# A change to a kernel

A Trainium2 kernel in raw Bass. Each change is traced through the code before it is run; then its result is given, and at the end why.

## The inputs

From the reference program:

~~~python
kernel_name = 'mk_gnn_ffn_d2_gnn_r16_cf9c41'
~~~

The reference program's inputs, by name, type and shape:

~~~text
x: float32 [625, 768]
src: int32 [10000]
dst: int32 [10000]
edge_type_34: int32 [10000]
L0_gnn_W1: float32 [768, 768]
L0_gnn_a_src1: float32 [8, 96]
L0_gnn_a_dst1: float32 [8, 96]
L0_gnn_b1: float32 [768]
L0_gnn_W2: float32 [768, 768]
L0_gnn_a_src2: float32 [1, 768]
L0_gnn_a_dst2: float32 [1, 768]
L0_gnn_b2: float32 [768]
L0_ffn_v_w: float32 [768]
L0_ffn_v_b: float32 []
L0_ffn_gate_w: float32 [768, 8]
L0_ffn_gate_b: float32 [8]
L0_ffn_w1: float32 [8, 768, 192]
L0_ffn_b1: float32 [8, 192]
L0_ffn_w2: float32 [8, 192, 768]
L0_ffn_b2: float32 [8, 768]
L0_ffn_out_w: float32 [2, 768]
L0_ffn_out_b: float32 [768]
L0_ffn_bk_scale: float32 [768]
L1_gnn_W_rel: float32 [34, 768, 768]
L1_gnn_W_root: float32 [768, 768]
L1_gnn_b_rgcn: float32 [768]
L1_gnn_W_gcn: float32 [768, 768]
L1_gnn_b_gcn: float32 [768]
L1_ffn_Wr: float32 [768, 8]
L1_ffn_w1: float32 [8, 768, 192]
L1_ffn_w3: float32 [8, 768, 192]
L1_ffn_w2: float32 [8, 192, 768]
L1_ffn_s1: float32 [768, 192]
L1_ffn_s3: float32 [768, 192]
L1_ffn_s2: float32 [192, 768]
~~~

## The kernel

This version passes the check below. Parts that the changes do not touch are left out, as marked.

~~~python
import concourse.bass as bass
from concourse import mybir
from contextlib import ExitStack, contextmanager
N, D = 625, 768
P = 125
T = N // P
K = D // 128
EDGES = 10000
EP = 125
ET = EDGES // EP
REL = 34
HEADS, HC = 8, D // 8
# ... lines 13 to 16 left out
BC = 25
GT = EDGES // T // 128 + 2
GE = GT * 128
AHEAD = 8
RT = 2
MORE = -(-N // 128) - RT
LIST = 1000
# ... lines 24 to 41 stand in the diff
    ("turn4", [0, 2, 2, 1]), ("relations", [REL + EXTRA, REL, REL + EXTRA, REL]),
    ("messages", [2, 1, 1, 1]), ("gcn_sum", [1, 2, 2, 1]), ("gcn_w", [0, 0, 2, 3]),
# ... lines 44 to 48 left out
ITEMS = [(None, t) for t in range(SH)] + [(e, j) for e in range(NE) for j in range(RT)] + [(MORE_OF, 0)]
OWN = SH + NE * RT + 1
LISTS_AT = [None, None, SH, SH + 1]
RANKS_FROM = SH
# ... lines 53 to 64 left out
def ranked(n):
    k, rest = divmod(n - RANKS_FROM, 2)
    return k if rest == 0 and 0 <= k < NE else None
def at(i, b, per, more=0):
# ... lines 69 to 71 left out
BEFORE, _n = {}, [0, 0, 0, 0]
for _name, _jobs in STAGES:
    BEFORE[_name] = list(_n)
    _n = [a + b for a, b in zip(_n, _jobs)]
# ... lines 76 to 83 stand in the diff
GROUPS2 = [(0, 1), (1, 3), (3, 5)]
TURN4 = [(1, 0), (2, 0), (3, 0), (1, 1), (2, 1)]
STD_BEFORE = {1: 0, 2: 1, 3: 1 + T, 4: 1 + 2 * T}
class Track:
    def __init__(self, eng, own):
        self.eng, self.own, self.n, self.extra = eng, own, 0, None
    def __call__(self, ins):
        ins.then_inc(self.own, 1)
        self.n += 1
# ... lines 93 to 100 stand in the diff
    @contextmanager
    def turns(self, n, signals):
        start = self.n
        with self.eng.Fori(0, n) as i:
            self.extra = i * signals
            yield i
        assert self.n - start == signals, (self.n - start, signals)
        self.extra = None
        self.n = start + signals * n
def build(nc, x, src, dst, etype, w):
    f32, f32r, bf16 = mybir.dt.float32, mybir.dt.float32r, mybir.dt.bfloat16
    i32, u32, i16 = mybir.dt.int32, mybir.dt.uint32, mybir.dt.int16
    ALU, ACT, AX = mybir.AluOpType, mybir.ActivationFunctionType, mybir.AxisListType
# ... lines 114 to 126 left out
    with ctx:
        def sb(name, shape, dt=f32, where=ctx):
            return where.enter_context(nc.sbuf_tensor(name, shape, dt))
        def sem(name):
            return ctx.enter_context(nc.semaphore(name))
        x_res = sb("x_res", [P, T, D])
        xn_all = sb("xn", [128, T, D])
        xn = xn_all[0:P, :, :]
        xT = sb("xT", [128, K, N])
        counts = sb("counts", [P, T, N + REL])
        cnt = counts[:, :, 0:N]
        ident = sb("ident", [128, 128])
        ones = sb("ones", [128, 128])
# ... lines 140 to 146 left out
        t5 = sb("t5", [P, 8, T])
        dinv = sb("dinv", [P, T])
        evw = sb("evw", [EP, ET])
        dstf = sb("dstf", [EP, ET])
        zidx = sb("zidx", [EP, ET], u32)
        iota_all = sb("iota16", [128, T * 128], i16)
        iota16 = iota_all[0:P, :]
        rec = sb("rec", [EP, ET, 4])
# ... lines 155 to 161 stand in the diff
        pos = sb("pos", [P, T, REL + 1])
        poscol = sb("poscol", [P, T])
        more_n = sb("more_n", [1, 2], i32)
        rest_n = more_n[:, 1:2]
# ... lines 166 to 172 left out
        before16, ones16 = sb("before16", [P, P], bf16), sb("ones16", [P, P], bf16)
# ... lines 174 to 176 left out
        PS = ctx.enter_context(nc.psum_tensor("PS", [128, 8 * BANK], f32))
        def slot(q):
            return PS[:, q * 2 * BANK:(q + 1) * 2 * BANK]
        full = [sem(f"slot{q}_full") for q in range(4)]
        free = [sem(f"slot{q}_free") for q in range(4)]
        act_step, dve_step, pool_step = sem("act_step"), sem("dve_step"), sem("pool_step")
        consts_ready = sem("consts_ready")
# ... lines 184 to 190 stand in the diff
        h_ready, cols_ready, r_ready = sem("h_ready"), sem("cols_ready"), sem("r_ready")
        exps_ready, probs_ready, agg_taken = sem("exps_ready"), sem("probs_ready"), sem("agg_taken")
        sums_ready = sem("sums_ready")
        elu_in, elu_exp = sem("elu_in"), sem("elu_exp")
        logits_in, logits_exp = sem("logits_in"), sem("logits_exp")
        deg_ready, deg_sqrt = sem("deg_ready"), sem("deg_sqrt")
# ... lines 197 to 205 left out
        tables_ready = sem("tables_ready")
# ... lines 207 to 230 left out
        begun = sem("begun")
        out_stored = sem("out_stored")
        g = ExitStack()
        with g:
            negm = sb("negm", [P, T, N], f32, g)
# ... lines 236 to 239 left out
            al = sb("al", [P, T, 2, HEADS], f32, g)
            al_low = sb("al_low", [P, T, HEADS], f32, g)
            exp_of_one = sb("exp_of_one", [P, 1], f32, g)
            rcol = [sb(f"rcol{b}", [P, T, 2], f32, g) for b in range(2)]
            smax = sb("smax", [P, 5, T], f32, g)
# ... lines 245 to 248 left out
            smore = sb("smore", [1, 2, MANY], f32, g)
            ran = sb("ran", [P, 3, REL], f32, g)
            gcount = sb("gcount", [P, 2, T], f32, g)
            gmax = sb("gmax", [1, 1], f32, g)
            rel_row = sb("rel_row", [P, 3, REL], f32, g)
            with ExitStack() as edges:
# ... lines 255 to 267 stand in the diff
        with g:
            hT = sb("hT", [128, FK + 2, N], f32, g)
# ... lines 270 to 282 left out
            S = sb("S", [BC, BC + 2, 8], f32, g)
# ... lines 284 to 352 left out
            earlier = sb("earlier", [P, T, N], f32, g)
# ... lines 354 to 370 left out
        def extra_of(eng, m, what, first=0):
# ... lines 372 to 376 left out
        def further_tiles(eng, tile, number=rest_n, most=MANY - EXTRA):
# ... lines 378 to 380 left out
                    tile(m)
        def elu_of(t):
# ... lines 383 to 388 stand in the diff
            sp.dma_start(eint[:, 0, :], src.rearrange("(p j) -> p j", j=ET)).then_inc(ld_edges, 16)
            sp.dma_start(eint[:, 1, :], dst.rearrange("(p j) -> p j", j=ET)).then_inc(ld_edges, 16)
            sp.dma_start(eint[:, 2, :], etype.rearrange("(p j) -> p j", j=ET)).then_inc(ld_edges, 16)
            sp.dma_start(x_res[:, :, :], x.rearrange("(t p) d -> p t d", p=P)).then_inc(ld_x, 16)
# ... lines 393 to 402 left out
            sp.wait_ge(tables_ready, INV_TABLE)
            sp.dma_start(inv_dram.rearrange("(t p r) o -> p t (r o)", p=P, r=REL), inv[:, :, :]).then_inc(inv_stored, 16)
# ... lines 405 to 416 left out
            with sp.If(total > FEW):
                for n in range(FEW, MANY, FEW):
                    rows = min(FEW, MANY - n) * 128
# ... lines 420 to 531 left out
            def load_dynamic2(e, w13_signal, w2e_signal):
# ... lines 533 to 535 left out
                sp.dma_start(w2e[NE % RING][:, :, :], v2[bass.ds(e, 1)].rearrange("e p c d -> p (e c) d")).then_inc(w2e_signal, 16)
# ... lines 537 to 546 left out
            for t in range(T):
                sp.wait_ge(tile_done, t + 1)
                for first, end in ((0, EVEN), (EVEN, P)):
                    sp.dma_start(out[t * P + first:t * P + end, :], x_res[first:end, t, :]).then_inc(out_stored, 16)
            sp.wait_ge(out_stored, 32 * T)
        @block.gpsimd
# ... lines 553 to 558 stand in the diff
            step.do(pool.memset(ident[:, :], 0.0))
            step.do(pool.affine_select(out=ident[:, :], in_=ident[:, :], compare_op=ALU.not_equal, fill=1.0,
                                       base=0, pattern=[[-1, 128]], channel_multiplier=1))
            pool.sem_inc(consts_ready, 1)
# ... lines 563 to 565 left out
            step.do(pool.memset(before[:, :], 1.0))
            step.do(pool.affine_select(out=before[:, :], in_=before[:, :], compare_op=ALU.is_gt, fill=0.0,
# ... lines 568 to 580 stand in the diff
                for n in range(AHEAD):
                    pool.indirect_dma_start(evwb[:, n:n + 1], None, inv_dram,
# ... lines 583 to 585 left out
                pool.wait_ge(evw_loaded, j * (16 * AHEAD) + 16 * AHEAD)
                step(pool.tensor_copy(evw[:, bass.ds(j * AHEAD, AHEAD)], evwb[:, :]))
                pool.wait_ge(rows_loaded, j * (16 * AHEAD) + 16 * AHEAD)
                step.do(pool.tensor_copy(zidx[:, bass.ds(j * AHEAD, AHEAD)], zidxb[:, :]))
            pool.sem_inc(evw_ready, 1)
# ... lines 591 to 597 stand in the diff
                pool.sem_inc(begun, 1)
                for k in range(n):
                    pool.indirect_dma_start(edge_dram, bass.IndirectOffsetOnAxis(ap=idxb2[:, k:k + 1], axis=0), recb[:, k, :], None,
                                            bounds_check=T * GE - 1, oob_is_err=False).then_inc(rec_stored, 16)
            assert EARLY % BATCH == 0
            with step.turns(EARLY // BATCH, 2) as j:
                pool.sem_inc(begun, 1)
                scatter_records(j * BATCH, BATCH)
                pool.wait_ge(rec_stored, j * (16 * BATCH) + 16 * BATCH)
                pool.sem_inc(begun, 1)
            def gather_x(b, k, tiles=RT):
                pool.wait_ge(rows_ready, 2 * k + b + 1)
                pool.sem_inc(begun, 1)
# ... lines 611 to 659 left out
            for i in range(T):
                step(pool.affine_select(out=earlier[:, i, :], in_=earlier[:, i, :], compare_op=ALU.is_gt, fill=0.0,
                                        base=i * P, pattern=[[-1, N]], channel_multiplier=1))
# ... lines 663 to 687 left out
        def _(act):
            step = Track(act, act_step)
            def evict(stage, q, k, dst_ap, src_ap, signal=None):
                act.wait_ge(full[q], BEFORE[stage][q] + k + 1)
                ins = act.activation(dst_ap, src_ap, ACT.Copy)
                step.do(ins)
# ... lines 694 to 714 stand in the diff
            hv = hx[:, :, :].rearrange("p t (h c) -> p t h c", c=HC + 1)
            for t, (q, n) in enumerate(W1_SLOT):
# ... lines 717 to 722 stand in the diff
                for t in range(T):
                    for q, to, bias in ((1, e1[b], al[:, t, 0, bass.ds(h, 1)]), (2, e2[b], al_low[:, t, bass.ds(h, 1)])):
                        if t == 0:
                            act.wait_ge(full[q], h + BEFORE["heads1"][q] + 1)
# ... lines 727 to 731 left out
                    if t < T - 1:
                        ins.then_inc(exps_ready, 1)
                act.sem_inc(exps_ready, 1)
# ... lines 735 to 989 left out
        def _(dve):
            step = Track(dve, dve_step)
            do = step.do
            def tt(o, a, b, op):
                return dve.tensor_tensor(o, a, b, op)
            def ts(o, a, s1, s2, op0, op1=None):
                return dve.tensor_scalar(o, a, s1, s2, op0) if op1 is None else dve.tensor_scalar(o, a, s1, s2, op0, op1)
            def free_slot(q):
                dve.sem_inc(free[q], 1)
# ... lines 999 to 1016 left out
            def norm_tile(n, source, t):
# ... lines 1018 to 1026 left out
                dve.sem_inc(xn_ready, 1)
# ... lines 1028 to 1031 left out
            dve.wait_ge(consts_ready, 1)
            do(dve.tensor_copy(ef[:, :, :], eint[:, :, :]))
            step(dve.tensor_copy(dstf[:, :], ef[:, 1, :]))
# ... lines 1035 to 1091 stand in the diff
            do(dve.scalar_tensor_tensor(pos[:, :, 0:REL], slot(1)[0:P, 0:T * REL].rearrange("p (t r) -> p t r", t=T), 1.0,
                                        pres[:, :, :], ALU.add, ALU.mult))
# ... lines 1094 to 1105 left out
            upto = a
            do(tt(rel_row[:, 2, :], ran[:, upto, :], ran[:, 2, :], ALU.subtract))
            dve.wait_ge(consts_ready, 2)
# ... lines 1109 to 1111 left out
            do(tt(further[:, :, :], further[:, :, :], rel_row[:, 1, :].unsqueeze(1).broadcast_to([P, T, REL]), ALU.mult))
            do(tt(further[:, :, :], further[:, :, :], rel_row[:, 0, :].unsqueeze(1).broadcast_to([P, T, REL]), ALU.add))
# ... lines 1114 to 1136 stand in the diff
                for t in range(T):
                    step(dve.tensor_scalar(inlist[b][:, t, :], iota16[:, 0:RT * 128], poscol[:, t:t + 1], None, ALU.is_equal))
# ... lines 1139 to 1148 left out
            def rows(q, b, n=RT):
                L = slot(q)[:, LIST:LIST + 2 * n].rearrange("p (j c) -> p j c", c=2)
# ... lines 1151 to 1160 stand in the diff
            do(dve.reciprocal(dinv[:, :], dinv[:, :]))
            hv = hx[:, :, :].rearrange("p t (h c) -> p t h c", c=HC + 1)
# ... lines 1163 to 1165 left out
            for t in range(T):
# ... lines 1167 to 1173 left out
                for i in MASKS_WITH.get(t, ()):
                    q, n = MASK_SLOT[i]
                    dve.wait_ge(full[q], BEFORE["mask"][q] + n + 1)
                    do(ts(negm[:, i, :].rearrange("p (t c) -> p t c", c=P), psT(q)[0:P, :, 0:P], 0.0, t5[:, 6, i:i + 1],
                          ALU.is_equal, ALU.mult))
                    free_slot(q)
# ... lines 1180 to 1253 stand in the diff
                o = slot(q)[0:P, c:c + HC + 1]
                dve.wait_ge(full[q], BEFORE["last_sums"][q] + n + 1)
# ... lines 1256 to 1304 left out
            def agg2():
                for i in range(T):
                    q = (3, 0)[i % 2]
                    base = BEFORE["heads2"][q] + (1 if q == 0 else 0)
# ... lines 1309 to 1395 left out
            def spectral_steps():
# ... lines 1397 to 1451 left out
                for d in range(2):
                    X, Y = sol[:, d, 1:, :], sol[:, d, 0:BC, :]
# ... lines 1454 to 1825 left out
        def _(pe):
            def take(stage, q, k):
                n = k + BEFORE[stage][q]
                if not isinstance(n, int) or n > 0:
                    pe.wait_ge(free[q], n)
            def piece(o, c0, n):
                while n:
                    m = min(n, BANK - c0 % BANK)
# ... lines 1834 to 1887 stand in the diff
                take("w1", q, n)
                for k in range(K):
                    for side in range(2):
# ... lines 1891 to 1896 stand in the diff
                    for m in range(T):
# ... lines 1898 to 1908 left out
            def target_rows(stage, b, h, k):
                pe.wait_ge(r_ready, h + 1)
# ... lines 1911 to 2169 left out
            with pe.Else():
# ... lines 2171 to 2175 left out
                ROOTS_FIRST = 1
# ... lines 2177 to 2419 left out
~~~

## The check

Each version is built for the chip and then run in the instruction-level simulator with its race detector on. The run must end, and the outputs must be finite and agree with the reference within bounds. A version can fail by a data race, a semaphore race, a deadlock, NaN or inf, wrong values, a read of memory that it has not written, or a refusal by the build. The simulator fills memory that was never written with NaN and refuses most reads of bytes that still belong to an earlier tile.

## Change 1, to the kernel above

~~~diff
--- before.py
+++ after.py
@@ -24,18 +24,28 @@
 FIRST = REL * RT * 128
 FEW = 4
 ZRING = 11
-CIDX_TABLE, IN_ROW_TABLE, PRES_TABLE, INV_TABLE, ZROW_TABLE, EPLACE_TABLE, MORE_TABLE, EXTRA_TABLE = range(1, 9)
+CIDX_TABLE, GROUP_TABLE, PRES_TABLE, RELC_TABLE, ZROW_TABLE, INV_TABLE, MORE_TABLE, EXTRA_TABLE = range(1, 9)
 EVEN = 120
 EARLY, BATCH = ET - 2 * (REL // 2 - 1), 12
-BARE, MIXED = 1, 5
+PAIR = -(-N // 2)
+PACK = 4096
+UNPACK_BIAS = -0.488
+PK = REL + PAIR
+HOT_REL = T * 128
+HOT_DST = HOT_REL + REL
+HOT_W = HOT_REL + 352
+REGION = 2048
+ROUND = [0, 24, 56, ET]
+FOUR = 4
+assert (PACK - 1) // EP >= max(b - a for a, b in zip(ROUND, ROUND[1:])) and T * PK + PAIR <= REGION
 EXTRA = 2
 MANY = -(-EDGES * MORE // ((RT + MORE - 1) * 128 + 1))
 HALF = D // 2
 BANK = 512
 EPS = 1e-5
 STAGES = [
-    ("edges", [1, 1, 1, 1]), ("turn1", [2, 2, 1, 1]), ("ranks", [0, 1, 1, 0]),
-    ("w1", [3, 2, 0, 0]), ("mask", [0, 0, 3, 2]), ("heads1", [HEADS - 1, HEADS, HEADS, HEADS]),
+    ("rows", [0, 0, 0, 1]), ("turn1", [0, 0, 3, 3]), ("relations_of", [1, 0, 0, 0]), ("ranks", [0, 1, 0, 0]),
+    ("w1", [0, 0, 3, 2]), ("mask", [3, 2, 0, 0]), ("heads1", [HEADS - 1, HEADS, HEADS, HEADS]),
     ("last_sums", [0, 2, 0, 2]), ("turn_w2", [3, 3, 2, 2]), ("heads2", [3, 2, 1, 3]),
     ("turn3", [0, 3, 2, 0]), ("route1", [0, 0, 1, 2]), ("lists", [0, 0, 2, 0]), ("inner1", [6, 6, 0, 0]),
     ("outer1", [2, 1, 1, 1]),
@@ -76,8 +86,8 @@
 GCN_SUM = [(1, 0), (2, 0), (3, 0), (0, 0), (1, 1), (2, 1)]
 GCN_W = [(3, 0), (2, 0), (3, 1), (2, 1), (3, 2)]
 TURN6 = [(0, 0), (1, 0), (0, 1), (1, 1), (2, 0)]
-W1_SLOT = [(0, 0), (1, 0), (0, 1), (1, 1), (0, 2)]
-MASK_SLOT = [(2, 0), (3, 0), (2, 1), (3, 1), (2, 2)]
+W1_SLOT = [(2, 0), (3, 0), (2, 1), (3, 1), (2, 2)]
+MASK_SLOT = [(0, 0), (1, 0), (0, 1), (1, 1), (0, 2)]
 MASKS_WITH = {1: (0, 1), 2: (2, 3), 3: (4,)}
 LAST_SUMS = [(3, 0, BANK), (1, 0, 0), (1, 1, BANK), (3, 1, 0), (3, 1, HC + 1)]
 TARGETS2 = [(1, 0), (2, 0), (1, 1)]
@@ -93,8 +103,6 @@
         return ins
     def sync(self):
         self.eng.wait_ge(self.own, self.n if self.extra is None else self.n + self.extra)
-    def but(self, last):
-        self.eng.wait_ge(self.own, self.n - last if self.extra is None else self.n - last + self.extra)
     def do(self, ins):
         self(ins)
         self.sync()
@@ -155,7 +163,7 @@
         grec = sb("grec", [128, T * GT, 4])
         grow = sb("grow", [128, T * GT], u32)
         eplace = sb("eplace", [EP, ET], u32)
-        in_row = sb("in_row", [EP, T])
+        in_row = sb("in_row", [EP, T], bf16)
         idxb2 = sb("idxb2", [EP, BATCH], u32)
         recb = sb("recb", [EP, BATCH, 4])
         crowded = sb("crowded", [1, 1], i32)
@@ -184,7 +192,8 @@
         ld_edges, ld_x, ld_gate, ld_rows = sem("ld_edges"), sem("ld_x"), sem("ld_gate"), sem("ld_rows")
         ld_w1, ld_w2 = sem("ld_w1"), sem("ld_w2")
         onehots_ready, onehots_used = sem("onehots_ready"), sem("onehots_used")
-        cnt_ready, inv_stored = sem("cnt_ready"), sem("inv_stored")
+        inv_stored = sem("inv_stored")
+        high_ready, region_free, groups_ready = sem("high_ready"), sem("region_free"), sem("groups_ready")
         evw_loaded, evw_ready = sem("evw_loaded"), sem("evw_ready")
         idx_used = sem("idx_used")
         var_ready, std_ready, xn_ready, xT_ready = sem("var_ready"), sem("std_ready"), sem("xn_ready"), sem("xT_ready")
@@ -255,13 +264,16 @@
                 iota34 = sb("iota34", [EP, REL], i16, edges)
                 eint = sb("eint", [EP, 3, ET], i32, edges)
                 ef = sb("ef", [EP, 3, ET], f32, edges)
-                hot_s = [sb(f"hot_s{b}", [EP, N], bf16, edges) for b in range(AHEAD)]
-                hot_dr = [sb(f"hot_dr{b}", [EP, N + REL], bf16, edges) for b in range(AHEAD)]
-                pres = sb("pres", [P, T, REL], f32, edges)
+                iota_tiles = sb("iota_tiles", [128, T * 128], i16, edges)
+                dst_pair = sb("dst_pair", [EP, 2, ET], f32, edges)
+                onehot = sb("onehot", [EP, AHEAD, HOT_W], bf16, edges)
+                pres = sb("pres", [P, T, REL], bf16, edges)
                 before = sb("before", [P, P], f32, edges)
                 zrow = sb("zrow", [P, T, REL], u32, edges)
                 further = sb("further", [P, T, REL], f32, edges)
                 inv = sb("inv", [P, T, REL], f32, edges)
+                limb = [sb(f"limb{n}", [P, T, PAIR], i16, edges) for n in range(3)]
+                rel_high = [sb(f"rel_high{n}", [REL, PAIR], i16, edges) for n in range(3)]
             e1 = [sb(f"e1_{b}", [P, T, N], f32, g) for b in range(2)]
             e2 = [sb(f"e2_{b}", [P, T, N], f32, g) for b in range(2)]
         g = ExitStack()
@@ -383,6 +395,18 @@
             b, t = divmod(t, T - 1)
             return e1[b][:, :, :].rearrange("p t n -> p (t n)")[:, t * D:(t + 1) * D]
         psT = lambda q: slot(q)[:, 0:T * 128].rearrange("p (t c) -> p t c", c=128)
+        def packed(n):
+            first = n % 2 * REGION
+            return PS[0:P, first:first + T * PK].rearrange("p (t c) -> p t c", c=PK)
+        def packed_relations(n):
+            first = n % 2 * REGION + T * PK
+            return PS[0:REL, first:first + PAIR]
+        scratch = e2[1][:, :, :].rearrange("p t n -> p (t n)")
+        in_group, upto_a, upto_b, tmp_g = (scratch[:, n * T * ET:(n + 1) * T * ET].rearrange("p (g j) -> p g j", g=T) for n in range(4))
+        spare = negm[:, :, :].rearrange("p t n -> p (t n)")
+        low_part = spare[:, 0:T * PAIR].rearrange("p (t c) -> p t c", c=PAIR)
+        relc = spare[0:REL, T * PAIR:(T + 2) * PAIR]
+        rel_part = spare[0:REL, (T + 2) * PAIR:(T + 3) * PAIR]
         block = ctx.enter_context(nc.Block())
         @block.sync
         def _(sp):
@@ -553,6 +577,7 @@
         def _(pool):
             step = Track(pool, pool_step)
             step(pool.iota(iota_all[:, :], [[1, T * 128]], base=0, channel_multiplier=0, allow_small_or_imprecise_dtypes=True))
+            step(pool.iota(iota_tiles[:, :], [[P, T], [1, 128]], base=0, channel_multiplier=0, allow_small_or_imprecise_dtypes=True))
             step(pool.iota(iota34[:, :], [[1, REL]], base=0, channel_multiplier=0, allow_small_or_imprecise_dtypes=True))
             step(pool.iota(rev[:, :], [[-1, NE]], base=NE, channel_multiplier=0, allow_small_or_imprecise_dtypes=True))
             step(pool.memset(ones[:, :], 1.0))
@@ -568,13 +593,47 @@
                                        base=0, pattern=[[1, P]], channel_multiplier=-1))
             step(pool.tensor_copy(before16[:, :], before[:, :]))
             step.do(pool.memset(ones16[:, :], 1.0))
+            step.do(pool.memset(xn_all[96:128, :, :], 0.0))
             pool.sem_inc(consts_ready, 1)
             step.do(pool.memset(grec[:, :, :], 0.0))
             step.do(pool.memset(rec[:, :, 3], 0.0))
             pool.sem_inc(cleared, 1)
+            pool.wait_ge(tables_ready, CIDX_TABLE)
+            for n in range(T):
+                step(pool.tensor_scalar(upto_a[:, n, :], dstf[:, :], float(n * P), None, ALU.is_ge))
+            step.sync()
+            step(pool.tensor_tensor(in_group[:, 0:T - 1, :], upto_a[:, 0:T - 1, :], upto_a[:, 1:T, :], ALU.subtract))
+            step.do(pool.tensor_copy(in_group[:, T - 1, :], upto_a[:, T - 1, :]))
+            step.do(pool.tensor_copy(upto_a, in_group))
+            n, ga, gb = 1, upto_a, upto_b
+            while n < ET:
+                step(pool.tensor_copy(gb[:, :, 0:n], ga[:, :, 0:n]))
+                step.do(pool.tensor_tensor(gb[:, :, n:ET], ga[:, :, n:ET], ga[:, :, 0:ET - n], ALU.add))
+                n, ga, gb = 2 * n, gb, ga
+            step.do(pool.tensor_copy(in_row[:, :], ga[:, :, ET - 1]))
+            pool.sem_inc(groups_ready, 1)
+            step(pool.tensor_tensor(ga, ga, in_group, ALU.subtract))
+            step.do(pool.tensor_scalar(gb, in_group, 0.0, None, ALU.mult))
+            for n in range(1, T):
+                step(pool.tensor_scalar(gb[:, n, :], in_group[:, n, :], float(n * P), None, ALU.mult))
+            step.sync()
+            for n in range(1, T):
+                step.do(pool.tensor_tensor(gb[:, 0, :], gb[:, 0, :], gb[:, n, :], ALU.add))
+            step(pool.tensor_tensor(rec[:, :, 2], dstf[:, :], gb[:, 0, :], ALU.subtract))
+            pool.wait_ge(tables_ready, GROUP_TABLE)
+            step.do(pool.tensor_tensor(ga, ga, gcount[:, 0, :].unsqueeze(2).broadcast_to([P, T, ET]), ALU.add))
+            step.do(pool.tensor_scalar(tmp_g, ga, float(GE), 1e6, ALU.is_ge, ALU.mult))
+            step.do(pool.tensor_tensor(ga, ga, tmp_g, ALU.add))
+            for n in range(1, T):
+                step(pool.tensor_scalar(ga[:, n, :], ga[:, n, :], float(n * GE), None, ALU.add))
+            step.sync()
+            step.do(pool.tensor_tensor(ga, ga, in_group, ALU.mult))
+            for n in range(1, T):
+                step.do(pool.tensor_tensor(ga[:, 0, :], ga[:, 0, :], ga[:, n, :], ALU.add))
+            step.do(pool.tensor_copy(eplace[:, :], ga[:, 0, :]))
+            pool.sem_inc(groups_ready, 1)
             pool.wait_ge(inv_stored, 16)
             pool.wait_ge(zrow_stored, 16)
-            pool.wait_ge(tables_ready, CIDX_TABLE)
             with step.turns(ET // AHEAD, 3) as j:
                 step.do(pool.tensor_copy(idxb[:, :, :], cidx[:, :, bass.ds(j * AHEAD, AHEAD)]))
                 pool.sem_inc(begun, 1)
@@ -591,7 +650,6 @@
             step(pool.tensor_copy(rec[:, :, 0], zidx[:, :]))
             step.do(pool.tensor_copy(rec[:, :, 1], evw[:, :]))
             pool.wait_ge(grec_blank, 16)
-            pool.wait_ge(tables_ready, EPLACE_TABLE)
             def scatter_records(first, n):
                 step(pool.tensor_copy(idxb2[:, 0:n], eplace[:, bass.ds(first, n)]))
                 step.do(pool.tensor_copy(recb[:, 0:n, :], rec[:, bass.ds(first, n), :]))
@@ -694,21 +752,24 @@
                 act.sem_inc(free[q], 1)
                 if signal is not None:
                     act.sem_inc(signal, 1)
-            def turn(stage):
-                for k in range(K):
-                    evict(stage, k % 4, k // 4, xT[:, k, :].rearrange("p (t c) -> p t c", c=P), psT(k % 4)[:, :, 0:P], xT_ready)
             def root(ready, k, ap_out, ap_in):
                 act.wait_ge(ready, k)
                 step.do(act.activation(ap_out, ap_in, ACT.Sqrt))
                 act.sem_inc(std_ready, 1)
             def sides(q):
                 return slot(q).rearrange("p (b c) -> p b c", c=BANK)[0:P, :, 0:HALF]
+            def unpack_high(n):
+                act.wait_ge(onehots_used, ROUND[n + 1])
+                step(act.activation(limb[n][:, :, :], packed(n)[:, :, REL:PK], ACT.Copy, bias=UNPACK_BIAS, scale=1.0 / PACK))
+                step.do(act.activation(rel_high[n][:, :], packed_relations(n), ACT.Copy, bias=UNPACK_BIAS, scale=1.0 / PACK))
+                act.sem_inc(high_ready, 1)
+            unpack_high(0)
             root(var_ready, STD_BEFORE[1] + 1, rstd[:, :], t5[:, 0, :])
-            flat = counts[:, :, :].rearrange("p t n -> p (t n)")
-            for q in range(3):
-                evict("edges", q, 0, flat[:, q * 2 * BANK:(q + 1) * 2 * BANK], slot(q)[0:P, :])
-            act.sem_inc(cnt_ready, 1)
-            turn("turn1")
+            unpack_high(1)
+            for k in range(K):
+                q = 2 + k % 2
+                evict("turn1", q, k // 2, xT[:, k, :].rearrange("p (t c) -> p t c", c=P), psT(q)[:, :, 0:P], xT_ready)
+            unpack_high(2)
             act.wait_ge(deg_ready, 1)
             step.do(act.activation(dinv[:, :], t5[:, 7, :], ACT.Sqrt))
             act.sem_inc(deg_sqrt, 1)
@@ -717,6 +778,7 @@
                 evict("w1", q, n, hv[:, t, :, 0:HC].rearrange("p (b h) c -> p b h c", b=2),
                       sides(q).rearrange("p b (h c) -> p b h c", c=HC), h_ready)
             step.do(act.activation(exp_of_one[:, :], ones[0:P, 0:1], ACT.Exp))
+            act.wait_ge(groups_ready, 2)
             def exps1(b, h):
                 if not isinstance(h, int) or h >= 2:
                     act.wait_ge(full[3], h + BEFORE["heads1"][3])
@@ -1035,57 +1097,82 @@
             step(dve.scalar_tensor_tensor(cidx[:, 1, :], ef[:, 0, :], float(REL), ef[:, 2, :], ALU.mult, ALU.add))
             do(dve.scalar_tensor_tensor(cidx[:, 0, :], ef[:, 1, :], float(REL), ef[:, 2, :], ALU.mult, ALU.add))
             dve.sem_inc(tables_ready, 1)
-            def onehots(j, b, first):
-                if not first:
-                    dve.wait_ge(onehots_used, j + b - AHEAD + 1)
-                dve.tensor_scalar(hot_s[b][:, :], iota16[:, 0:N], ef[:, 0, bass.ds(j + b, 1)], None, ALU.is_equal)
-                dve.tensor_scalar(hot_dr[b][:, 0:N], iota16[:, 0:N], ef[:, 1, bass.ds(j + b, 1)], None, ALU.is_equal)
-                dve.tensor_scalar(hot_dr[b][:, N:N + REL], iota34[:, :], ef[:, 2, bass.ds(j + b, 1)], None,
-                                  ALU.is_equal).then_inc(onehots_ready, 1)
-            for b in range(AHEAD):
-                onehots(0, b, True)
-            with dve.Fori(1, 1 + BARE) as i:
-                for b in range(AHEAD):
-                    onehots(i * AHEAD, b, False)
-            dve.wait_ge(ld_x, 16)
-            do(dve.memset(xn_all[96:128, :, :], 0.0))
+            step(ts(dst_pair[:, 1, :], ef[:, 1, :], float(PAIR), None, ALU.is_ge))
+            step.sync()
+            step(dve.scalar_tensor_tensor(dst_pair[:, 0, :], dst_pair[:, 1, :], float(-PAIR), ef[:, 1, :], ALU.mult, ALU.add))
+            step.sync()
+            do(ts(dst_pair[:, 1, :], dst_pair[:, 1, :], float(PACK - 1), 1.0, ALU.mult, ALU.add))
+            def onehots(j):
+                b = j % AHEAD
+                if b % FOUR == 0:
+                    if j >= AHEAD:
+                        dve.wait_ge(onehots_used, j + FOUR - AHEAD)
+                    tt(onehot[:, b:b + FOUR, HOT_REL:HOT_DST], iota34[:, :].unsqueeze(1).broadcast_to([EP, FOUR, REL]),
+                       ef[:, 2, j:j + FOUR].unsqueeze(2).broadcast_to([EP, FOUR, REL]), ALU.is_equal)
+                dve.tensor_scalar(onehot[:, b, 0:HOT_REL], iota_tiles[0:EP, :], ef[:, 0, j:j + 1], None, ALU.is_equal)
+                dve.tensor_scalar(onehot[:, b, HOT_DST:HOT_DST + PAIR], iota16[:, 0:PAIR], dst_pair[:, 0, j:j + 1], dst_pair[:, 1, j:j + 1],
+                                  ALU.is_equal, ALU.mult).then_inc(onehots_ready, 1)
+            def unpack_steps(n):
+                v, rv = packed(n), packed_relations(n)
+                lows, relations = counts[:, :, 0:PAIR], counts[:, :, N:N + REL]
+                if n == 2:
+                    dve.wait_ge(high_ready, 3)
+                    do(tt(relations, relations, v[:, :, 0:REL], ALU.add))
+                    yield
+                dve.wait_ge(high_ready, n + 1)
+                step(dve.scalar_tensor_tensor(lows if n == 0 else low_part, limb[n][:, :, :], float(-PACK), v[:, :, REL:PK], ALU.mult, ALU.add))
+                yield
+                step(dve.scalar_tensor_tensor(relc[:, 0:PAIR] if n == 0 else rel_part, rel_high[n][:, :], float(-PACK), rv, ALU.mult, ALU.add))
+                if n == 0:
+                    step.do(dve.tensor_copy(relations, v[:, :, 0:REL]))
+                    dve.sem_inc(region_free, 1)
+                    return
+                yield
+                if n == 1:
+                    step(tt(relations, relations, v[:, :, 0:REL], ALU.add))
+                    step(tt(rel_high[0][:, :], rel_high[0][:, :], rel_high[1][:, :], ALU.add))
+                else:
+                    step(tt(relc[:, PAIR:2 * PAIR], rel_high[0][:, :], rel_high[2][:, :], ALU.add))
+                step.sync()
+                dve.sem_inc(region_free, 1)
+                yield
+                step(tt(lows, lows, low_part, ALU.add))
+                step(tt(relc[:, 0:PAIR], relc[:, 0:PAIR], rel_part, ALU.add))
+                yield
+                if n == 1:
+                    step(tt(limb[0][:, :, :], limb[0][:, :, :], limb[1][:, :, :], ALU.add))
+                else:
+                    step(tt(counts[:, :, PAIR:N], limb[0][:, :, 0:N - PAIR], limb[2][:, :, 0:N - PAIR], ALU.add))
+                step.sync()
+            NORM_FROM = 30
+            unpack0, unpack1 = unpack_steps(0), unpack_steps(1)
             first_norm = norm_steps(1, x_res)
-            for j in range((1 + BARE) * AHEAD, (1 + BARE + MIXED) * AHEAD):
-                onehots(j - j % AHEAD, j % AHEAD, False)
-                if j % 2:
+            for j in range(ET):
+                onehots(j)
+                if j == NORM_FROM:
+                    dve.wait_ge(ld_x, 16)
+                    dve.wait_ge(consts_ready, 2)
+                if j >= NORM_FROM and j % 2:
                     next(first_norm, None)
-            for _ in first_norm:
+                if j == ET - 2 * K + AHEAD - 1:
+                    dve.wait_ge(full[3], BEFORE["rows"][3] + 1)
+                    do(dve.tensor_copy(gcount[:, :, :], slot(3)[0:P, 0:2 * BANK].rearrange("p (b c) -> p b c", c=BANK)[:, :, 0:T]))
+                    free_slot(3)
+                    dve.sem_inc(tables_ready, 1)
+                if j in range(ROUND[1] + AHEAD, ROUND[1] + AHEAD + 8, 2):
+                    next(unpack0, None)
+                if j in range(ROUND[2] + AHEAD + 2, ET, 2):
+                    next(unpack1, None)
+            for _ in unpack1:
                 pass
-            with dve.Fori(1 + BARE + MIXED, ET // AHEAD) as i:
-                for b in range(AHEAD):
-                    onehots(i * AHEAD, b, False)
-            scratch = e2[1][:, :, :].rearrange("p t n -> p (t n)")
-            in_group, upto_a, upto_b, tmp_g = (scratch[:, n * T * ET:(n + 1) * T * ET].rearrange("p (g j) -> p g j", g=T) for n in range(4))
-            for n in range(T):
-                do(ts(in_group[:, n, :], dstf[:, :], float(n * P), None, ALU.is_ge))
-                do(dve.scalar_tensor_tensor(in_group[:, n, :], dstf[:, :], float((n + 1) * P), in_group[:, n, :], ALU.is_lt, ALU.mult))
-            do(dve.tensor_copy(upto_a, in_group))
-            n, ga, gb = 1, upto_a, upto_b
-            while n < ET:
-                step(dve.tensor_copy(gb[:, :, 0:n], ga[:, :, 0:n]))
-                do(tt(gb[:, :, n:ET], ga[:, :, n:ET], ga[:, :, 0:ET - n], ALU.add))
-                n, ga, gb = 2 * n, gb, ga
-            do(dve.tensor_copy(in_row[:, :], ga[:, :, ET - 1]))
-            dve.sem_inc(tables_ready, 1)
-            dve.wait_ge(full[3], BEFORE["edges"][3] + 1)
-            flat = counts[:, :, :].rearrange("p t n -> p (t n)")
-            rest = T * (N + REL) - 6 * BANK
-            do(dve.tensor_copy(flat[:, 6 * BANK:T * (N + REL)], slot(3)[0:P, 0:rest]))
-            dve.sem_inc(cnt_ready, 1)
-            step(ts(inv[:, :, :].rearrange("p t r -> p (t r)"), slot(3)[0:P, rest:rest + T * REL], 1.0, None, ALU.max))
-            do(dve.tensor_reduce(t5[:, 7, :], slot(3)[0:P, rest:rest + T * REL].rearrange("p (t r) -> p t r", r=REL), AX.X, ALU.add))
-            free_slot(3)
-            do(ts(t5[:, 7, :], t5[:, 7, :], 1.0, None, ALU.add))
-            dve.sem_inc(deg_ready, 1)
-            dve.wait_ge(cnt_ready, 2)
+            do(dve.tensor_reduce(gmax[:, :], gcount[0:1, 1, :], AX.X, ALU.max))
+            do(dve.tensor_copy(crowded[:, :], gmax[:, :]))
+            unpack2 = unpack_steps(2)
+            next(unpack2)
             do(ts(pres[:, :, :], counts[:, :, N:N + REL], 1.0, None, ALU.min))
             dve.sem_inc(tables_ready, 1)
-            do(dve.reciprocal(inv[:, :, :], inv[:, :, :]))
+            for _ in unpack2:
+                pass
             dve.sem_inc(tables_ready, 1)
             dve.wait_ge(full[1], BEFORE["ranks"][1] + 1)
             do(dve.memset(pos[:, :, REL:REL + 1], 0.0))
@@ -1114,23 +1201,18 @@
             do(tt(further[:, :, :], further[:, :, :], pos[:, :, 0:REL], ALU.add))
             do(ts(zrow[:, :, :], further[:, :, :], 0.0, None, ALU.max))
             dve.sem_inc(tables_ready, 1)
-            dve.wait_ge(full[2], BEFORE["ranks"][2] + 1)
-            do(dve.tensor_copy(gcount[:, :, :], slot(2)[0:P, 0:2 * BANK].rearrange("p (b c) -> p b c", c=BANK)[:, :, 0:T]))
-            free_slot(2)
-            do(dve.tensor_reduce(gmax[:, :], gcount[0:1, 1, :], AX.X, ALU.max))
-            do(dve.tensor_copy(crowded[:, :], gmax[:, :]))
-            do(tt(ga, ga, in_group, ALU.subtract))
-            do(tt(ga, ga, gcount[:, 0, :].unsqueeze(2).broadcast_to([P, T, ET]), ALU.add))
-            do(ts(tmp_g, ga, float(GE), 1e6, ALU.is_ge, ALU.mult))
-            do(tt(ga, ga, tmp_g, ALU.add))
-            for n in range(1, T):
-                do(ts(ga[:, n, :], ga[:, n, :], float(n * GE), None, ALU.add))
-            do(tt(ga, ga, in_group, ALU.mult))
-            do(dve.tensor_reduce(tmp_g[:, 0, :], ga.rearrange("p g j -> p j g"), AX.X, ALU.add))
-            do(dve.tensor_copy(eplace[:, :], tmp_g[:, 0, :]))
-            do(dve.tensor_copy(rec[:, :, 2], dstf[:, :]))
-            for n in range(1, T):
-                do(dve.scalar_tensor_tensor(rec[:, :, 2], in_group[:, n, :], float(-n * P), rec[:, :, 2], ALU.mult, ALU.add))
+            dve.wait_ge(full[0], BEFORE["relations_of"][0] + 1)
+            of_target = slot(0)[0:P, 0:T * REL]
+            step(ts(inv[:, :, :].rearrange("p t r -> p (t r)"), of_target, 1.0, None, ALU.max))
+            do(dve.tensor_reduce(t5[:, 7, :], of_target.rearrange("p (t r) -> p t r", r=REL), AX.X, ALU.add))
+            free_slot(0)
+            step(dve.reciprocal(inv[:, :, :], inv[:, :, :]))
+            do(ts(t5[:, 7, :], t5[:, 7, :], 1.0, None, ALU.add))
+            dve.sem_inc(deg_ready, 1)
+            dve.sem_inc(tables_ready, 1)
+            step(dve.tensor_copy(more_n[:, 0:1], ran[0:1, upto, REL - 1:REL]))
+            do(ts(smore[:, 0, 0:1], ran[0:1, upto, REL - 1:REL], float(-EXTRA), 0.0, ALU.add, ALU.max))
+            do(dve.tensor_copy(rest_n[:, :], smore[:, 0, 0:1]))
             dve.sem_inc(tables_ready, 1)
             def in_list(r, b):
                 do(dve.tensor_copy(poscol[:, :], pos[:, :, bass.ds(r, 1)].rearrange("p t o -> p (t o)")))
@@ -1151,10 +1233,6 @@
                 do(dve.tensor_copy(node[:, 0:n], L[:, :, 0]))
                 do(dve.scalar_tensor_tensor(xrow[:, b, 0:n], L[:, :, 1], 128.0, node[:, 0:n], ALU.mult, ALU.add))
                 dve.sem_inc(rows_ready, 1)
-            step(dve.tensor_copy(more_n[:, 0:1], ran[0:1, upto, REL - 1:REL]))
-            do(ts(smore[:, 0, 0:1], ran[0:1, upto, REL - 1:REL], float(-EXTRA), 0.0, ALU.add, ALU.max))
-            do(dve.tensor_copy(rest_n[:, :], smore[:, 0, 0:1]))
-            dve.sem_inc(tables_ready, 1)
             do(ts(t5[:, 6, :], t5[:, 7, :], 1.0, -2e30, ALU.is_gt, ALU.mult))
             do(ts(t5[:, 6, :], t5[:, 6, :], 1e30, None, ALU.add))
             dve.wait_ge(deg_sqrt, 1)
@@ -1180,74 +1258,54 @@
             do(ts(al_low[:, :, :], al[:, :, 0, :], 0.2, None, ALU.mult))
             def maxima(b, h, q, k):
                 dve.wait_ge(full[q], k)
+                dve.sem_inc(begun, 1)
                 for i in range(T):
                     step(dve.tensor_tensor_reduce(e1[b][:, i, :].rearrange("p (t c) -> p t c", c=P),
                                                   negm[:, i, :].rearrange("p (t c) -> p t c", c=P), psT(q)[0:P, :, 0:P],
                                                   1.0, -3e38, ALU.add, ALU.max, smax[:, 0, i:i + 1]))
                 step.sync()
                 free_slot(q)
-            def shift_steps(b, h):
-                target = al[:, :, 1, h]
-                step(tt(smax[:, 1, :], smax[:, 0, :], target, ALU.add))
-                yield
-                step.but(1)
-                step(dve.scalar_tensor_tensor(smax[:, 2, :], smax[:, 1, :], 0.2, smax[:, 1, :], ALU.mult, ALU.max))
-                yield
-                step.but(1)
+                target = al[:, :, 1, bass.ds(h, 1)].rearrange("p t o -> p (t o)")
+                do(tt(smax[:, 1, :], smax[:, 0, :], target, ALU.add))
+                do(dve.scalar_tensor_tensor(smax[:, 2, :], smax[:, 1, :], 0.2, smax[:, 1, :], ALU.mult, ALU.max))
                 step(tt(rcol[b][:, :, 0], target, smax[:, 2, :], ALU.subtract))
-                dve.scalar_tensor_tensor(rcol[b][:, :, 1], target, 0.2, smax[:, 2, :], ALU.mult, ALU.subtract).then_inc(r_ready, 1)
-            def shift(b, h):
-                for _ in shift_steps(b, h):
-                    step.sync()
+                do(dve.scalar_tensor_tensor(rcol[b][:, :, 1], target, 0.2, smax[:, 2, :], ALU.mult, ALU.subtract))
+                dve.sem_inc(r_ready, 1)
+            def weigh(b, h):
+                for t in range(T):
+                    if isinstance(h, int):
+                        dve.wait_ge(exps_ready, h * T + t + 1)
+                    do(tt(e2[b][:, t, :], e1[b][:, t, :], e2[b][:, t, :], ALU.max))
+                    do(dve.scalar_tensor_tensor(e2[b][:, t, :], e2[b][:, t, :], 1.0, cnt[:, t, :], ALU.min, ALU.mult))
+                dve.sem_inc(probs_ready, 1)
             def head_out(b):
                 return slot(3)[0:P, b * BANK:b * BANK + T * (HC + 1)].rearrange("p (t c) -> p t c", c=HC + 1)
-            def head_sum_steps(b, h):
+            def head_sums(b, h):
                 dve.wait_ge(full[3], h + BEFORE["heads1"][3] + 2)
-                step(ts(smax[:, 3 + b, :], head_out(b)[:, :, HC], 1e-16, None, ALU.add))
-                yield
-                step.but(1)
-                dve.reciprocal(smax[:, 3 + b, :], smax[:, 3 + b, :]).then_inc(sums_ready, 1)
-            def larger(b, h, t):
-                dve.wait_ge(exps_ready, h * T + t + 1)
-                step(tt(e2[b][:, t, :], e1[b][:, t, :], e2[b][:, t, :], ALU.max))
-            def counted(b, t):
-                return dve.scalar_tensor_tensor(e2[b][:, t, :], e2[b][:, t, :], 1.0, cnt[:, t, :], ALU.min, ALU.mult)
-            def head(b, h):
-                shifts = shift_steps(1 - b, h + 1) if 0 < h < HEADS - 1 else iter(())
-                sums = head_sum_steps(b, h - 2) if h >= 2 else iter(())
-                next(shifts, None)
-                larger(b, h, 0)
-                next(shifts, None)
-                larger(b, h, 1)
-                next(shifts, None)
-                step.but(1)
-                step(counted(b, 0))
-                next(sums, None)
-                larger(b, h, 2)
-                next(sums, None)
-                step.but(1)
-                step(counted(b, 1))
-                for t in range(2, T):
-                    if t + 1 < T:
-                        larger(b, h, t + 1)
-                    step.but(1)
-                    if t + 1 < T:
-                        step(counted(b, t))
-                    else:
-                        counted(b, t).then_inc(probs_ready, 1)
-                if h + 2 < HEADS:
+                do(ts(smax[:, 3 + b, :], head_out(b)[:, :, HC], 1e-16, None, ALU.add))
+                do(dve.reciprocal(smax[:, 3 + b, :], smax[:, 3 + b, :]))
+                dve.sem_inc(sums_ready, 1)
+            def head(b, h, more):
+                if not isinstance(h, int):
+                    dve.wait_ge(exps_ready, h * T + T)
+                weigh(b, h)
+                if not (isinstance(h, int) and h == 0):
+                    head_sums(1 - b, h - 1)
+                if more:
                     maxima(b, h + 2, 0, h + 2 + BEFORE["heads1"][0])
+            HEAD_STEPS = 2 * T + T + 4 + 2
             dve.wait_ge(xT_ready, K)
             dve.wait_ge(inv_stored, 16)
             dve.wait_ge(zrow_stored, 16)
             maxima(0, 0, 3, BEFORE["heads1"][3] + 1)
-            shift(0, 0)
             maxima(1, 1, 0, BEFORE["heads1"][0] + 1)
-            shift(1, 1)
-            for h in range(HEADS):
-                head(h % 2, h)
-            for _ in head_sum_steps(0, HEADS - 2):
-                step.sync()
+            for b in range(2):
+                head(b, b, True)
+            with step.turns(HEADS // 2 - 2, 2 * HEAD_STEPS) as i:
+                for b in range(2):
+                    head(b, i * 2 + 2 + b, True)
+            for b in range(2):
+                head(b, HEADS - 2 + b, False)
             dve.wait_ge(agg_taken, HEADS - 1)
             def last_sum(t):
                 q, n, c = LAST_SUMS[t]
@@ -1834,54 +1892,64 @@
                     yield o, c0, m
                     c0, o, n = c0 + m, o + m, n - m
             pe.wait_ge(consts_ready, 1)
-            def count(b, start):
+            def count(b, n, start):
+                first = n % 2 * REGION
                 for i in range(T):
-                    for o, c, m in piece(0, i * (N + REL), N + REL):
-                        pe.matmul(PS[0:P, c:c + m], hot_s[b][:, i * P:(i + 1) * P], hot_dr[b][:, o:o + m],
+                    for o, c, m in piece(0, first + i * PK, PK):
+                        pe.matmul(PS[:, c:c + m], onehot[:, b, i * 128:(i + 1) * 128], onehot[:, b, HOT_REL + o:HOT_REL + o + m],
                                   start=start and c % BANK == 0, stop=False, skip_group_check=True)
-                for i in range(T):
-                    c = T * (N + REL) + i * REL
-                    last = pe.matmul(PS[0:P, c:c + REL], hot_dr[b][:, i * P:(i + 1) * P], hot_dr[b][:, N:N + REL],
-                                     start=False, stop=False, skip_group_check=True)
-                return last
-            for b in range(AHEAD):
-                pe.wait_ge(onehots_ready, b + 1)
-                count(b, b == 0).then_inc(onehots_used, 1)
-            with pe.Fori(1, ET // AHEAD) as i:
-                for b in range(AHEAD):
-                    pe.wait_ge(onehots_ready, i * AHEAD + b + 1)
-                    count(b, False).then_inc(onehots_used, 1)
-            pe.wait_ge(onehots_used, ET)
-            for q in range(4):
-                pe.sem_inc(full[q], 1)
-            def turn(stage, source, ready):
-                ready()
-                for k in range(K):
-                    take(stage, k % 4, k // 4)
+                return pe.matmul(PS[:, first + T * PK:first + REGION], onehot[:, b, HOT_REL:HOT_REL + 128], onehot[:, b, HOT_DST:HOT_DST + PAIR],
+                                 start=False, stop=False, skip_group_check=True)
+            def count_chunk(j, n):
+                pe.wait_ge(onehots_ready, j + 1)
+                count(j % AHEAD, n, j == ROUND[n]).then_inc(onehots_used, 1)
+            for n in range(2):
+                for j in range(ROUND[n], ROUND[n] + AHEAD):
+                    count_chunk(j, n)
+                with pe.Fori(ROUND[n] // AHEAD + 1, ROUND[n + 1] // AHEAD) as i:
+                    for b in range(AHEAD):
+                        pe.wait_ge(onehots_ready, i * AHEAD + b + 1)
+                        count(b, n, False).then_inc(onehots_used, 1)
+            pe.wait_ge(region_free, 1)
+            pe.wait_ge(consts_ready, 2)
+            for j in range(ROUND[2], ET):
+                count_chunk(j, 2)
+                k = j - (ET - 2 * K)
+                if k == 0:
+                    pe.wait_ge(region_free, 2)
+                    pe.wait_ge(groups_ready, 1)
+                    take("rows", 3, 0)
+                    pe.matmul(slot(3)[0:P, 0:T], before16[:, :], in_row[:, :], start=True, stop=True)
+                    pe.matmul(slot(3)[0:P, BANK:BANK + T], ones16[:, :], in_row[:, :], start=True, stop=True).then_inc(full[3], 1)
+                    pe.wait_ge(xn_ready, T)
+                if k >= 0 and k % 2 == 0:
+                    k //= 2
+                    take("turn1", 2 + k % 2, k // 2)
                     for t in range(T):
-                        mm = pe.transpose(psT(k % 4)[:, t, 0:P], source[:, t, k * 128:(k + 1) * 128], ident[0:P, 0:P])
-                    mm.then_inc(full[k % 4], 1)
+                        mm = pe.transpose(psT(2 + k % 2)[:, t, 0:P], xn[:, t, k * 128:(k + 1) * 128], ident[0:P, 0:P])
+                    mm.then_inc(full[2 + k % 2], 1)
             def spread(q, column):
                 for t in range(T):
                     mm = pe.matmul(psT(q)[0:P, t, 0:P], column(t).broadcast_to([P, P]), ident[0:P, 0:P],
                                    start=True, stop=True)
                 mm.then_inc(full[q], 1)
-            turn("turn1", xn, lambda: pe.wait_ge(xn_ready, T))
-            pe.wait_ge(cnt_ready, 2)
-            pe.wait_ge(tables_ready, PRES_TABLE)
-            pe.wait_ge(consts_ready, 2)
-            take("ranks", 1, 0)
-            for i in range(T):
-                for t in range(i + 1):
-                    pe.matmul(slot(1)[0:P, i * REL:(i + 1) * REL], before[:, :] if t == i else ones[0:P, 0:P], pres[:, t, :],
-                              start=(t == 0), stop=(t == i))
-            pe.wait_ge(tables_ready, IN_ROW_TABLE)
-            take("ranks", 2, 0)
-            pe.matmul(slot(2)[0:P, 0:T], before[:, :], in_row[:, :], start=True, stop=True)
-            pe.matmul(slot(2)[0:P, BANK:BANK + T], ones[0:P, 0:P], in_row[:, :], start=True, stop=True).then_inc(full[2], 1)
-            for t in range(T):
-                mm = pe.matmul(slot(1)[0:P, BANK:BANK + REL], ones[0:P, 0:P], pres[:, t, :], start=(t == 0), stop=(t == T - 1))
-            mm.then_inc(full[1], 1)
+            def relations_of_targets():
+                pe.wait_ge(tables_ready, RELC_TABLE)
+                pe.wait_ge(region_free, 3)
+                take("relations_of", 0, 0)
+                for t in range(T):
+                    mm = pe.transpose(slot(0)[0:P, t * REL:(t + 1) * REL], relc[:, t * P:(t + 1) * P], ident[0:REL, 0:REL])
+                mm.then_inc(full[0], 1)
+            def source_ranks():
+                pe.wait_ge(tables_ready, PRES_TABLE)
+                take("ranks", 1, 0)
+                for i in range(T):
+                    for t in range(i + 1):
+                        pe.matmul(slot(1)[0:P, i * REL:(i + 1) * REL], before16[:, :] if t == i else ones16[:, :], pres[:, t, :],
+                                  start=(t == 0), stop=(t == i))
+                for t in range(T):
+                    mm = pe.matmul(slot(1)[0:P, BANK:BANK + REL], ones16[:, :], pres[:, t, :], start=(t == 0), stop=(t == T - 1))
+                mm.then_inc(full[1], 1)
             pe.wait_ge(ld_w1, 16)
             pe.wait_ge(xT_ready, XT_TURNED[1])
             for t, (q, n) in enumerate(W1_SLOT):
@@ -1891,6 +1959,10 @@
                         mm = pe.matmul(slot(q)[0:P, side * BANK:side * BANK + HALF], xT[:, k, t * P:(t + 1) * P],
                                        gw[0][:, k, side * HALF:(side + 1) * HALF], start=(k == 0), stop=(k == K - 1))
                 mm.then_inc(full[q], 1)
+                if t == 0:
+                    source_ranks()
+                if t == 1:
+                    relations_of_targets()
                 for i in MASKS_WITH.get(t, ()):
                     q, n = MASK_SLOT[i]
                     take("mask", q, n)
~~~

### Trace

1. Hunks in order.
- Constants: table numbers renumbered; PAIR, PACK, PK, HOT_*, REGION and ROUND added; STAGES redistributes `full`/`free` counts for "rows", "turn1", "relations_of", "ranks", "w1" and "mask".
- W1_SLOT and MASK_SLOT swap slots. `but` is removed.
- `in_row` becomes bf16. `cnt_ready` goes; `high_ready`, `region_free` and `groups_ready` come.
- The edge buffers become `onehot`, `limb`, `rel_high`, `iota_tiles` and `dst_pair`; `pres` becomes bf16.
- Views `packed`, `packed_relations`, `scratch` (in `e2[1]`) and `spare` (in `negm`) are added.
- Pool takes over the grouping of edges. ACT gains `unpack_high`. DVE gets new one-hots, `unpack_steps` and looped heads. PE counts in three rounds and gains `source_ranks` and `relations_of_targets`.

2. Numbers. PAIR=313, PK=347, T*PK=1735, and 1735+313=2048=REGION. HOT_REL=640, HOT_DST=674, the last written column is 986, HOT_W=992. Are unwritten columns read? `count` reads 640+o to 640+o+m with o+m at most 347, so it ends at 987; the relation matmul reads 640:768 and 674:987. Columns 987 to 991 are never read, so this closes.

3. Accumulation bits. Pieces start at 0, 347, 512, 694, 1024, 1041, 1388 and 1536. Every bank's first matmul is at a multiple of 512 with start on, over 128 output partitions. The relation matmul lands on 1735 to 2047 in bank 3 after that bank's start, on clear bits. That matches the Trainium skill's PSUM page: a first matmul clears its bank, and a later one overwrites where the bit is clear.

4. Packing. The weight is 1 or 4095+1=4096. ROUND gives 24, 32 and 24 chunks, so a low part is at most 32*125=4000, and a total is at most 4000*4097=16388000, below 2^24. v/4096-0.488 lies within 0.489 of the high part, so rounding to nearest gives it. The Trainium skill does not say how ACT rounds to i16; the bias is plainly chosen for nearest.

5. Scratch overlay. Does `e2[1]` share bytes with live edge buffers? Summed in bytes: 68+960+960+1280+640+15872+340+500+680*3+9390+1878 = 33928 before padding. If `e1`/`e2` start at the same base, `e2[1]` begins at 37500. Pool's `scratch` is therefore beyond `onehot`, and ACT's `act.wait_ge(groups_ready, 2)` stands before the exponentials. Closed for a stacked layout.

6. Waits in the rounds. DVE's onehots(32) waits for 28 used. The first `unpack0` step at j=32 waits high_ready 1 (24 used), and the second at j=34 gives region_free 1, which PE needs before chunk 56. `unpack1` steps run at j=66, 68, 70; the third gives region_free 2. PE at j=68 has counted 69 chunks and then waits region_free 2; onehots(68) needs 64, so DVE reaches 70. At j=75 DVE waits for "rows", which PE posts before its `xn_ready` wait.

7. The norm steps: odd j from 31 to 75 are 23 calls before onehots(76) needs 72 used. `norm_steps` is largely left out, so whether 23 suffice is not shown. The old code took 20 and then drained the rest. No verdict is placed here.

8. Round 2 reuses region 0, columns 0 to 2047, which are slots 0 and 1. Who may overwrite these afterwards? `relations_of_targets` writes slot 0 after `pe.wait_ge(tables_ready, RELC_TABLE)` and `pe.wait_ge(region_free, 3)`. That one is ordered behind all reads of round 2.

9. `source_ranks` writes slot 1. Its waits are `pe.wait_ge(tables_ready, PRES_TABLE)` with PRES_TABLE=3, and `take("ranks", 1, 0)`. BEFORE["ranks"][1] adds rows 0, turn1 0, relations_of 0, so n=0 and `take` issues no wait. It writes PS columns 1024 to 1193 (i*34, five tiles) and 1536 to 1569, on partitions 0 to 124. Is round 2 fully read when tables_ready becomes 3?

10. DVE order. tables_ready 1 comes after `cidx`, 2 after `gcount`. Then `next(unpack2)` runs to the first yield for n==2: it waits high_ready 3 and adds `v[:, :, 0:REL]` to `relations`. Next come `pres`, then `dve.sem_inc(tables_ready, 1)`, giving 3. Only after this does `for _ in unpack2` issue the `low_part` operation on `v[:, :, REL:PK]`, with v = packed(2), and the `rel_part` operation on `rv`, both in the same region 0.

11. The overlap in columns. `low_part` for t=3 reads 3*347+34=1075 to 1387; PE writes 1024 to 1193. For t=4 it reads 1422 to 1734; PE writes 1536 to 1569. `rv` at 1735 to 2047 is in bank 3 too. So bytes 1075 to 1193 and 1536 to 1569 are shared, and banks 2 and 3 are shared by PE writes and DVE reads.

12. Could another wait order them? Before `source_ranks`, PE waits ld_w1, xT_ready, and free[2] for w1 (BEFORE 3, from ACT's turn1 evictions). ACT's evictions precede its unpack_high(2), and none depends on DVE's later steps. PE's region_free waits so far were for 1 and 2. region_free 3 comes after `low_part` and `rel_part`, and PE first waits on it in `relations_of_targets`, at t==1, after `source_ranks` at t==0. Nothing closes this. The PSUM page says the hardware does not arbitrate such accesses, and that they need a semaphore by bank and quadrant.

13. Timing: after tables_ready 3, DVE still has a 1565-element PSUM read, over a microsecond, while PE, waiting on exactly that count, starts 34-column matmuls at once if its w1 tile is done. Even if PE is late, no edge orders the two.

14. Remaining places, briefly. INV_TABLE=6 comes after ZROW 5, and MORE 7 follows, matching the DVE order. `relc` in `negm` ends at 2504 of 3125 floats; the masks overwrite it on DVE only after `full[0]` of relations_of. Pool touches only SBUF in its new block.

15. Weighing. The packing, bank starts, overlays and round waits hold as printed; step 7 stays unknown. The certain fault is the pair of steps 9 to 12: `source_ranks` writes slot 1 on PRES_TABLE while DVE's `low_part` and `rel_part` reads of the same PSUM region are ordered by region_free 3, for which that function does not wait. The forecast is that the race detector reports a PSUM data race between TensorE and VectorE.

Verdict before the run: it fails with a data race (chance of passing: 7 in 100).

### Result

The version failed with a data race.

~~~text
PsumBankConflict: PSUM bank conflict (core 0): DVE READ(PS) and the earlier PE WRITE(PS) both use PSUM bank 2, partitions 0-31, and nothing orders them: the earlier instruction is PE instruction #766 and engine DVE is only synchronized with PE instructions through #752.
Prior Instruction I-8306 :  PE Matmult out=[dt.float32@PS_set+1058:[[4096, 125], [1, 34]]] in=[dt.bfloat16@pres_set:[[170, 125], [1, 34]], dt.bfloat16@ones16_set:[[125, 125], [1, 125]]] start_tensor_calc=True stop_tensor_calc=False tile_size=(128, 128) tile_position=(0, 0) 
Current Instruction I-3920 : DVE TensorScalarPtr wait:S[high_ready]>=3 out=[dt.float32@negm_set:[[3125, 125], [1, 1565]]] in=[dt.int16@limb2_set:[[1565, 125], [1, 1565]], -4096, dt.float32@PS_set+34:[[4096, 125], [347, 5], [1, 313]]] op0=AluOpType.mult reverse0=False op1=AluOpType.add reverse1=False apply_transpose=False is_tensor_scalar_addr=False is_scalar_tensor_tensor=True is_tensor_tensor_scan=False negate_second_output=False  update:S[dve_step]++1
~~~

## Trying a fix

Steps 9 to 12 found it. PE #766 writes `PS` from 1058, the i=1 block of `source_ranks`; DVE I-3920 is the `low_part` read of `packed(2)` in bank 2. The repair must put `region_free` 3 before the first matmul of `source_ranks`.

~~~diff
--- before.py
+++ after.py
@@ -1943,4 +1943,5 @@
             def source_ranks():
                 pe.wait_ge(tables_ready, PRES_TABLE)
+                pe.wait_ge(region_free, 3)
                 take("ranks", 1, 0)
                 for i in range(T):
~~~

The third `region_free` follows a sync behind DVE's last reads of region 0, and DVE reached them through `high_ready` 3, so ACT's reads are covered too. Between PRES_TABLE and that increment DVE waits for nothing from `source_ranks`, so no cycle arises. The run reached the ranks, so step 7's norm count did not deadlock. A hidden fault in the looped heads or left-out lines remains the main risk. Chance of passing: 81 in 100.

The patched version passed the check.

The run confirms that ordering `source_ranks` behind `region_free` 3 clears the race, in the simulator only; nothing ran on a chip. The patch cures the fault. It gives up the overlap of the rank products, and of PE's work queued behind them, with DVE's last reads of region 0. The same wait in `relations_of_targets` is now redundant but harmless. This wait is not the only possible repair, as "must" suggests: raising the PRES_TABLE count only after `unpack2` has finished would order the products behind the same reads. The looped heads were checked only together with everything else.

## Why change 1 failed

The deciding rule is the one that the Trainium skill's PSUM page gives: two engines that use one bank and quadrant must be ordered by a semaphore, whatever columns they touch. In the starting kernel `pe.wait_ge(cnt_ready, 2)` stood before these products, behind the last copy of the counts out of PSUM. Change 1 removed it. The fault is real on a chip too: by that page a collision raises an error and spoils reads, and a matmul that lands first overwrites counts not yet unpacked (not run).

The trace in hindsight. The forecast before the run was right, and for the true cause. Steps 9 to 12 decided it.

Step 11 is incomplete in "bytes 1075 to 1193 and 1536 to 1569 are shared": these are columns, and tile 2 reads 694+34=728 to 1040, so 1024 to 1040 are shared as well.

Step 14 is false in "`relc` in `negm` ends at 2504": `relc` ends at 7*313=2191, and `rel_part` ends at 2504.

Step 4 rests on an assumed rounding to nearest, step 5 on an assumed stacked layout, and step 7 on the left-out `norm_steps`. The patched version keeps all three and passes, which settles those doubts for the check.

To carry over. When a PSUM region is unpacked in several steps and a table-ready count is raised between them, check that every later access by another engine to the same bank and quadrant is ordered behind the last read, not just behind that table.
